# A change to a kernel

A Trainium2 kernel in raw Bass. Each change is traced through the code before it is run; then its result is given, and at the end why.

## The inputs

From the reference program:

~~~python
kernel_name = 'mk_seq_postln_d2_jaxref_r4_3b41f1'
~~~

The reference program's inputs, by name, type and shape:

~~~text
L0_attn_hidden_states: float32 [1, 4096, 256]
L0_attn_Wq: float32 [256, 256]
L0_attn_bq: float32 [256]
L0_attn_Wk: float32 [256, 256]
L0_attn_bk: float32 [256]
L0_attn_Wv: float32 [256, 256]
L0_attn_bv: float32 [256]
L0_ffn_Wg: float32 [256, 8]
L0_ffn_Wu: float32 [8, 256, 512]
L0_ffn_Wd: float32 [8, 512, 256]
L0_ffn_W1: float32 [256, 512]
L0_ffn_W2: float32 [512, 256]
L1_attn_Wk: float32 [256, 256]
L1_attn_Wv: float32 [256, 256]
L1_attn_Wr: float32 [256, 256]
L1_attn_Wo: float32 [256, 256]
L1_attn_time_decay: float32 [256]
L1_attn_time_first: float32 [256]
L1_attn_mixer_scale: float32 [256]
L1_attn_Wfc: float32 [1024, 256]
L1_attn_Wmlp: float32 [256, 1024]
L1_attn_mlp_scale: float32 [256]
L1_ffn_Wg: float32 [256, 8]
L1_ffn_bg: float32 [8]
L1_ffn_W1: float32 [8, 256, 1024]
L1_ffn_W2: float32 [8, 256, 1024]
L1_ffn_W3: float32 [8, 1024, 256]
~~~

## The kernel

This version passes the check below. Parts that the changes do not touch are left out, as marked.

~~~python
from contextlib import ExitStack
import concourse.bass as bass
from concourse import mybir
F32 = mybir.dt.float32
F32R = mybir.dt.float32r
I32 = mybir.dt.int32
U32 = mybir.dt.uint32
ALU = mybir.AluOpType
ACT = mybir.ActivationFunctionType
AX = mybir.AxisListType
P = 128
T = 4096
D = 256
KD = D // P
TT = T // P
GRP = 512
NGRP = T // GRP
# ... lines 18 to 24 left out
TERMS = ((0, 0), (0, 1), (1, 0))
# ... lines 26 to 31 left out
    def sb(self, name, shape, dt=F32):
        return self.ctx.enter_context(self.nc.sbuf_tensor(f"{self.tag}_{name}", shape, dt))
    def ps(self, name, shape, dt=F32):
        return self.ctx.enter_context(self.nc.psum_tensor(f"{self.tag}_{name}", shape, dt))
    def sem(self, name):
        sem = self.nc.alloc_semaphore(f"{self.tag}_{name}")
        taken.append(sem)
        return sem
# ... lines 40 to 45 left out
def project_qkv(nc, hsT, WqT, bq, WkT, bk, WvT, bv, qk_d, v_d):
    with ExitStack() as ctx:
        m = Mem(nc, ctx, "qkv")
        w = m.sb("w", [P, 3, KD, D])
        w_part = [m.sb(f"w_part{u}", [P, 3, KD, D], F32R) for u in range(2)]
# ... lines 51 to 67 left out
        w_high, w_low, x_high, x_low = (m.sem(a) for a in ("w_high", "w_low", "x_high", "x_low"))
        NW = 8 * 16
        block = ctx.enter_context(nc.Block())
        @block.sync
        def _(sp):
            for i, a in enumerate((WqT, WkT, WvT)):
                sp.dma_start(w[:, i], a.rearrange("(k p) n -> p k n", p=P)).then_inc(weights_in, 16)
            for i, a in enumerate((bq, bk)):
# ... lines 76 to 80 left out
            for i in range(0, NGRP // 2):
# ... lines 82 to 85 left out
        def _(act):
            act.wait_ge(weights_in, NW)
            act.wait_ge(scaled, 1)
            nc.scalar.copy(w_part[0][:, :, :, :], w[:, :, :, :]).then_inc(w_high, 1)
            def high_x(g, s):
# ... lines 91 to 93 left out
                nc.scalar.copy(x_part[s][0][:, :, :], x[s][:, :, :]).then_inc(x_high, 1)
# ... lines 95 to 102 left out
            def step(g, s):
                if exists(g + 1):
                    high_x(g + 1, 1 - s)
                if exists(g):
                    finish(g)
            skewed(-1, 0, step)
        @block.vector
        def _(dve):
            nc.vector.memset(v[:, :, :, :, HD:VW], 1.0).then_inc(ones_set, 1)
            dve.wait_ge(weights_in, NW)
            nc.vector.tensor_scalar(b_colq[:, 0, :], b_col[:, 0, :], 0.25, None, ALU.mult)
            nc.vector.tensor_copy(b_colq[:, 1, :], b_col[:, 1, :]).then_inc(scaled, 1)
            dve.wait_ge(w_high, 1)
            nc.vector.tensor_tensor(w_part[1][:, :, :, :], w[:, :, :, :], w_part[0][:, :, :, :].bitcast(F32),
                                    ALU.subtract).then_inc(w_low, 1)
            def low_x(g, s):
                dve.wait_ge(x_high, g + 1)
                nc.vector.tensor_tensor(x_part[s][1][:, :, :], x[s][:, :, :], x_part[s][0][:, :, :].bitcast(F32),
                                        ALU.subtract).then_inc(x_low, 1)
            def finish(i):
                for j in range(4):
# ... lines 124 to 128 left out
                    nc.vector.tensor_tensor(part[s][:, 1, :], whole[:, s, :], part[s][:, 0, :].bitcast(F32),
                                            ALU.subtract).then_inc(low_done, 1)
# ... lines 131 to 135 left out
            def step(g, s):
                if exists(g + 1):
                    low_x(g + 1, 1 - s)
                if exists(g):
                    finish(g)
            skewed(-1, 0, step)
        @block.tensor
        def _(pe):
            pe.wait_ge(w_low, 1)
            def project(i, s):
                pe.wait_ge(x_low, i + 1)
                products = [(k, *term) for k in range(KD) for term in TERMS]
                for j in range(4):
                    t, g = j // 2, j % 2
                    pe.wait_ge(whole_done, 4 * i + max(j - 1, 0))
                    for n, (k, wp, xp) in enumerate(products):
                        mm = nc.tensor.matmul(qk_ps[j % 2][:, :], w_part[wp][:, t, k, g * P:(g + 1) * P], x_part[s][xp][:, k, :],
                                              start=(n == 0), stop=(n == len(products) - 1))
                    mm.then_inc(qk_done, 1)
                    pe.wait_ge(v_copied, 4 * i + max(j - 1, 0))
                    for n, (k, xp, wp) in enumerate(products):
                        mm = nc.tensor.matmul(v_ps[j % 2][:, :], x_part[s][xp][:, k, j * P:(j + 1) * P], w_part[wp][:, 2, k, :],
                                              start=(n == 0), stop=(n == len(products) - 1))
# ... lines 159 to 161 left out
        def _(pool):
            dst = qk_d.rearrange("t h (g p) n -> p t h g n", p=P)
            pool.wait_ge(ones_set, 1)
            for i in range(0, NGRP):
# ... lines 166 to 174 left out
            pool.wait_ge(v_out, 16 * NGRP)
            for s in range(2):
                pool.wait_ge(part_out[s], 16 * 2 * NGRP)
def attend(nc, qk_d, v_d, ident, ctx_d, sums_d):
# ... lines 179 to 189 left out
    with ExitStack() as ctx:
# ... lines 191 to 250 left out
        def load_queries(eng, p, c):
            for a in range(2):
                for i, h in enumerate((0, 0, 1)):
# ... lines 254 to 262 left out
        def _(sp):
            def load_globals(p):
                for a in range(2):
                    for i, h in enumerate((0, 1, 0)):
# ... lines 267 to 270 left out
            def load_keys(p, c):
                for a in range(2):
                    for i, h in enumerate((0, 1, 0)):
# ... lines 274 to 306 left out
        def _(pe):
            seen = set()
            def maxima(p, n, part):
# ... lines 310 to 320 left out
                bank, b = m_ps[u % 2], p % 2
                if kind == "b":
                    nc.tensor.matmul(bank[:, 0:2 * LOCAL].rearrange("p (a n) -> p a n", a=2), q[b][0:MROW, x, :],
                                     local_and_global(b, x), start=True, stop=True).then_inc(m_done, 1)
                else:
                    l, stretch = (0, NBLK - 1)[x // 8], x % 8
                    nc.tensor.matmul(bank[:, :], q[b][0:MROW, l, :], k[b][0:MROW, stretch * 512:(stretch + 1) * 512],
# ... lines 328 to 461 left out
        def _(dve):
# ... lines 463 to 481 left out
            def close(p):
                dve.wait_ge(m_reduced, (p + 1) * UNITS)
                for i, l in enumerate((0, NBLK - 1)):
# ... lines 485 to 529 left out
        def _(pool):
            heads = ctx_d.rearrange("(a f) n -> a f n", a=2)
            sums = sums_d.rearrange("(a f) n -> a f n", a=2)
            def copy_globals(p):
# ... lines 534 to 542 left out
                for i, (rows, to, tile) in enumerate(copies):
# ... lines 544 to 583 left out
def skewed(first, last, step):
    for g in range(first, NGRP + last):
        step(g, g % 2)
def exists(g):
    return not isinstance(g, int) or 0 <= g < NGRP
class Norm:
    def __init__(self, nc, m, x, ready, out_d, ident=None, xT=None, also=()):
# ... lines 591 to 598 left out
        self.bank = [m.ps(f"turn{k}", [P, GRP]) for k in range(KD)] if xT is not None else None
# ... lines 600 to 620 left out
    def apply(self, dve, g, s):
# ... lines 622 to 628 left out
        for j in range(GT):
            self.nc.vector.tensor_scalar(self.y[s][:, j, :], self.x[s][:, j, :], self.mean_var[s][:, j, 0:1],
                                         self.inv[s][:, j:j + 1], ALU.subtract, ALU.mult).then_inc(self.normed, 1)
    def turn(self, pe, g, s):
        pe.wait_ge(self.normed, GT * (g + 1))
        for k in range(KD):
            if beyond(g, 0):
                pe.wait_ge(self.copied, KD * (g - 1) + k + 1)
            for j in range(GT):
                mm = self.nc.tensor.transpose(self.bank[k][:, j * P:(j + 1) * P], self.y[s][:, j, k * P:(k + 1) * P],
                                              self.ident[:, :])
            mm.then_inc(self.turned, 1)
    def copy(self, act, g, s):
        for k in range(KD):
            act.wait_ge(self.turned, KD * g + k + 1)
            self.nc.scalar.copy(self.xT[:, k, bass.ds(g * GRP, GRP)], self.bank[k][:, :]).then_inc(self.copied, 1)
# ... lines 645 to 648 left out
    def finish(self, sp):
        for s in range(2):
            sp.wait_ge(self.stored[s], 16 * len(self.outs) * NGRP // 2)
def merge_heads(nc, hs, ctx_d, sums_d, ident, out_d, xT):
    with ExitStack() as ctx:
# ... lines 654 to 672 left out
            def step(g, s):
                if exists(g + 2):
                    if beyond(g, -1):
                        sp.wait_ge(added, GT * (g + 1))
                    load(g + 2, s)
                if exists(g):
                    norm.store(sp, g, s)
# ... lines 680 to 692 left out
            def step(g, s):
                if exists(g + 1):
                    bring(g + 1, 1 - s)
                if exists(g - 1):
                    norm.turn(pe, g - 1, 1 - s)
# ... lines 698 to 714 left out
            def step(g, s):
                if exists(g + 1):
                    divide(g + 1, 1 - s)
                if exists(g):
                    norm.apply(dve, g, s)
                if exists(g + 1):
                    norm.stats(dve, g + 1, 1 - s)
# ... lines 722 to 724 left out
            def step(g, s):
                if beyond(g, 1):
                    pool.wait_ge(norm.normed, GT * (g - 1))
                for j in range(GT):
                    pool.wait_ge(multiplied, GT * g + j + 1)
                    nc.gpsimd.tensor_tensor(x[s][:, j, :], scaled[j][:, :], hidden[s][:, j, :], ALU.add).then_inc(added, 1)
            skewed(0, 0, step)
        @block.scalar
        def _(act):
            def step(g, s):
                if exists(g):
                    norm.root(act, g, s)
                if exists(g - 1):
                    norm.copy(act, g - 1, 1 - s)
            skewed(0, 1, step)
def last_norm(nc, sum_d, out_d):
    with ExitStack() as ctx:
# ... lines 742 to 748 left out
        x_in = [m.sem(f"x_in{g}") for g in range(NGRP)]
# ... lines 750 to 757 left out
        def _(sp):
            for g in range(0, NGRP, 2):
                fetch(sp, g)
            for g in range(NGRP):
                sp.wait_ge(normed, GT * (g + 1))
                sp.dma_start(token_rows(out_d, g), out[:, g * GT:(g + 1) * GT, :]).then_inc(stored, 16)
            sp.wait_ge(stored, 16 * NGRP)
        @block.vector
        def _(dve):
# ... lines 767 to 781 left out
            for g in range(NGRP):
                if g + 1 < NGRP:
# ... lines 784 to 786 left out
        def _(act):
            for g in range(1, NGRP, 2):
# ... lines 789 to 795 left out
            for g in range(NGRP):
                if g + 1 < NGRP:
# ... lines 798 to 802 left out
def route(nc, tag, xT, Wg, bg, ident, upto, capacity, weight, weight_d, pos, table, tile_expert, prefetch, shared=None):
# ... lines 804 to 807 left out
    RING = 2 * TT // BURSTS
    KF = shared[0].shape[1] // P if shared else 1
    with ExitStack() as ctx:
# ... lines 811 to 814 left out
        S = [P, E, TT]
        value, low, hit, cand = (m.sb(a, S) for a in ("value", "low", "hit", "cand"))
# ... lines 817 to 839 left out
        turn_ps = [m.ps(f"turn_ps{i}", [P, GRP]) for i in range(2)]
# ... lines 841 to 843 left out
        col_ps = [bank[:, :].rearrange("p (j c) -> p j c", j=GT) for bank in turn_ps]
# ... lines 845 to 857 left out
        w_in, h_done, h_ready, y_done, y_copied, summed = (m.sem(a) for a in (
            "w_in", "h_done", "h_ready", "y_done", "y_copied", "summed"))
        w_high, w_low, x_high, x_low, h_whole, h_high = (m.sem(a) for a in (
            "w_high", "w_low", "x_high", "x_low", "h_whole", "h_high"))
# ... lines 862 to 864 left out
        step, exp_in, exp_done, labels_in, counted = m.sem("step"), m.sem("exp_in"), m.sem("exp_done"), m.sem("labels_in"), m.sem("counted")
# ... lines 866 to 869 left out
        NQ = P // QG
        NW = 16 * (1 + NQ * (bg is not None))
# ... lines 872 to 874 left out
        def _(sp):
# ... lines 876 to 888 left out
            if shared:
                sp.dma_start(w1, shared[0].rearrange("(k p) f -> p k f", p=P)).then_inc(w_in, 16)
                sp.dma_start(w2, shared[1].rearrange("(k p) f -> p k f", p=P)).then_inc(w_in, 16)
                for s in range(2):
                    sp.wait_ge(w_low, s + 1)
                    sp.dma_start(y[s][:, :, :], scratch_rows(shared[2], s)).then_inc(x_in[s], 16)
                prefetch(sp)
                def step(g, s):
                    if g == 1:
                        store_weights()
                    if exists(g):
                        sp.wait_ge(summed, GT * (g + 1))
                        sp.dma_start(scratch_rows(shared[3], g), y[s][:, :, :]).then_inc(part_out[s], 16)
                    if exists(g + 2):
                        sp.wait_ge(part_out[s], 16 * (g // 2 + 1))
                        sp.sem_inc(passed, 1)
                        sp.dma_start(y[s][:, :, :], scratch_rows(shared[2], g + 2)).then_inc(x_in[s], 16)
                skewed(0, 0, step)
                for s in range(2):
                    sp.wait_ge(part_out[s], 16 * NGRP // 2)
                sp.wait_ge(weight_out, 16)
        @block.tensor
        def _(pe):
            pe.wait_ge(wg_in, NW)
            pe.wait_ge(cleared, 3)
            for r in range(NGRP // NQ):
# ... lines 915 to 920 left out
            for r in range(NGRP // NQ):
# ... lines 922 to 939 left out
            def up(g, s):
                products = [(k, *term) for k in range(KD) for term in TERMS]
                pe.wait_ge(x_low, g + 1)
                for f in range(KF):
                    if beyond(g, 0) or f > 1:
                        pe.wait_ge(h_whole, KF * g + f - 1)
                    for n, (k, wp, xp) in enumerate(products):
                        mm = nc.tensor.matmul(h_ps[f % 2][:, :], w1_part[wp][:, k, f * P:(f + 1) * P],
                                              x_part[s][xp][:, k, :], start=(n == 0), stop=(n == len(products) - 1))
                    mm.then_inc(h_done, 1)
            def down(g, s):
                products = [(f, *term) for f in range(KF) for term in TERMS]
                pe.wait_ge(h_ready, KF * (g + 1))
                for j in range(GT):
                    if beyond(g, 0) or j > 1:
                        pe.wait_ge(y_copied, GT * g + j - 1)
                    for n, (f, hp, wp) in enumerate(products):
                        mm = nc.tensor.matmul(y_ps[j % 2][:, :], h_part[s][hp][:, f, j * P:(j + 1) * P],
                                              w2_part[wp][:, f, :], start=(n == 0), stop=(n == len(products) - 1))
                    mm.then_inc(y_done, 1)
            def step(g, s, bursts=False):
                up(g, s)
                if bursts:
                    burst(2 * g - BURSTS, 0)
                down(g - 1, 1 - s)
                if bursts:
                    burst(2 * g - BURSTS + 1, 1)
            pe.wait_ge(logits_in, NGRP // NQ)
            if shared:
                pe.wait_ge(w_low, 2)
# ... lines 970 to 974 left out
                for i in range(2, NGRP // 2):
                    for s in range(2):
                        step(2 * i + s, s, bursts=True)
                down(NGRP - 1, 1)
# ... lines 979 to 986 left out
        def _(act):
            act.wait_ge(wg_in, NW)
            for r in range(NGRP // NQ):
                act.wait_ge(row_done, r + 1)
                if bg is None:
                    nc.scalar.copy(logit_row[r], row_ps[r][:, :]).then_inc(row_copied, 1)
# ... lines 993 to 995 left out
            def exponentials():
                act.wait_ge(exp_in, 1)
                if capacity is None:
                    nc.scalar.activation(expo[:, :, :], low[:, :, :], ACT.Exp).then_inc(exp_done, 1)
                else:
                    nc.scalar.activation(total[:, :], pick[:, :], ACT.Exp).then_inc(exp_done, 1)
            def high_x(g, s):
                if beyond(g, 1):
                    act.wait_ge(h_done, KF * (g - 1))
                nc.scalar.copy(x_part[s][0][:, :, :], xT[:, :, bass.ds(g * GRP, GRP)]).then_inc(x_high, 1)
            def hide(g, s):
                if beyond(g, 1):
                    act.wait_ge(y_done, GT * (g - 1))
                for f in range(KF):
# ... lines 1010 to 1014 left out
                    nc.scalar.copy(h_part[s][0][:, f, :], whole[:, f % 2, :]).then_inc(h_high, 1)
            def take(g, s):
                for j in range(GT):
# ... lines 1018 to 1020 left out
                    nc.scalar.copy(product[:, j, :], y_ps[j % 2][:, :]).then_inc(y_copied, 1)
            def step(g, s):
                if exists(g + 1):
                    high_x(g + 1, 1 - s)
                if exists(g):
                    hide(g, s)
                if exists(g - 1):
                    take(g - 1, 1 - s)
            if shared:
                act.wait_ge(w_in, 32)
                nc.scalar.copy(w1_part[0][:, :, :], w1).then_inc(w_high, 1)
                nc.scalar.copy(w2_part[0][:, :, :], w2).then_inc(w_high, 1)
# ... lines 1033 to 1037 left out
        def _(pool):
            nc.gpsimd.iota(counts_i[:, :], pattern=[[1, P]], base=0, channel_multiplier=0).then_inc(iotas, 1)
            nc.gpsimd.iota(tokens_i[:, :].rearrange("p (g j) -> p g j", j=GT), pattern=[[GRP, NGRP], [1, GT]], base=0,
# ... lines 1041 to 1046 left out
            def low_x(g, s):
                pool.wait_ge(x_high, g + 1)
                nc.gpsimd.tensor_tensor(x_part[s][1][:, :, :], xT[:, :, bass.ds(g * GRP, GRP)],
                                        x_part[s][0][:, :, :].bitcast(F32), ALU.subtract).then_inc(x_low, 1)
            def low_h(g, s):
                for f in range(KF):
                    pool.wait_ge(h_high, KF * g + f + 1)
                    nc.gpsimd.tensor_tensor(h_part[s][1][:, f, :], whole[:, f % 2, :],
                                            h_part[s][0][:, f, :].bitcast(F32), ALU.subtract).then_inc(h_ready, 1)
            def step(g, s):
                if exists(g + 1):
                    low_x(g + 1, 1 - s)
                if exists(g):
                    low_h(g, s)
                if exists(g - 1):
                    add(g - 1, 1 - s)
            if shared:
                for i, (a, of) in enumerate(((w1_part, w1), (w2_part, w2))):
                    pool.wait_ge(w_high, i + 1)
                    nc.gpsimd.tensor_tensor(a[1][:, :, :], of, a[0][:, :, :].bitcast(F32),
                                            ALU.subtract).then_inc(w_low, 1)
                skewed(-1, 1, step)
        @block.vector
        def _(dve):
# ... lines 1071 to 1082 left out
            for r in range(NGRP // NQ):
# ... lines 1084 to 1094 left out
            for r in range(NGRP // NQ):
# ... lines 1096 to 1098 left out
            dve.wait_ge(logits_in, NGRP // NQ)
            if capacity is None:
                settle(nc.vector.tensor_reduce(top[0][:, :], over_experts(value), AX.X, ALU.max))
                nc.vector.tensor_tensor(low[:, :, :], value[:, :, :], to_experts(top[0][:, :]), ALU.subtract).then_inc(exp_in, 1)
# ... lines 1103 to 1106 left out
            for a in range(2):
                src = value if a == 0 else low
# ... lines 1109 to 1114 left out
                if a == 0:
                    settle(nc.vector.scalar_tensor_tensor(low[:, :, :], one[0][:, :, :], -BIG, value[:, :, :], ALU.mult, ALU.add))
# ... lines 1117 to 1122 left out
            else:
                nc.vector.tensor_tensor(pick[:, :], top[1][:, :], top[0][:, :], ALU.subtract).then_inc(exp_in, 1)
# ... lines 1125 to 1134 left out
            settle(nc.vector.tensor_tensor(place[:, :, :], upto_tile[:, :, :], tile_sum[:, :, :], ALU.subtract))
            settle(nc.vector.tensor_tensor(place[:, :, :], cum_ps, place[:, :, :], ALU.add))
            if capacity is None:
# ... lines 1138 to 1142 left out
                settle(nc.vector.tensor_tensor(base[:, :], end[:, :], tiles[:, :], ALU.subtract))
# ... lines 1144 to 1193 left out
def experts_gelu(nc, x_d, wu, wd, w_in, ident, table, tile_expert, weight_d, sum_d):
# ... lines 1195 to 1198 left out
    with ExitStack() as ctx:
# ... lines 1200 to 1242 left out
        def _(pe):
# ... lines 1244 to 1249 left out
            def up(n, s):
# ... lines 1251 to 1254 left out
                for i, (k, (xp, wp)) in enumerate((k, t) for k in range(KD) for t in TERMS):
                    mm = nc.tensor.matmul(h_ps[s][:, :], xT[s][xp][:, k * P:(k + 1) * P],
                                          wu_part[wp][:, k, bass.ds(e, 1), :].rearrange("p e f -> p (e f)"),
# ... lines 1258 to 1281 left out
            pe.wait_ge(w_in, 16 * (KD + KF))
# ... lines 1283 to 1296 left out
        def _(act):
            act.wait_ge(w_in, 16 * (KD + KF))
            for k, es in wu_pieces:
                nc.scalar.copy(wu_part[0][:, k, es, :], wu[:, k, es, :]).then_inc(wu_high, 1)
            for i in range(0, NT // 2):
                for s in range(2):
# ... lines 1303 to 1308 left out
                    nc.scalar.copy(hT[s][:, :], t_ps[s][:, :]).then_inc(hT_ready, 1)
        @block.vector
        def _(dve):
            def take_x(n, s):
# ... lines 1313 to 1317 left out
                nc.vector.tensor_tensor(xT[s][1][:, :], x_ps[:, :], xT[s][0][:, :].bitcast(F32),
                                        ALU.subtract).then_inc(xT_ready, 1)
# ... lines 1320 to 1325 left out
            for i, (k, es) in enumerate(wu_pieces):
                dve.wait_ge(wu_high, i + 1)
                nc.vector.tensor_tensor(wu_part[1][:, k, es, :], wu[:, k, es, :], wu_part[0][:, k, es, :].bitcast(F32),
                                        ALU.subtract).then_inc(wu_low, 1)
# ... lines 1330 to 1337 left out
def load_expert(sp, e, s, W1, W2, W3, w12, w3, w_in):
    ex = bass.ds(e, 1)
    for a, W in enumerate((W1, W2)):
        sp.dma_start(w12[s][:, a, :, :], W[ex].rearrange("e (k p) f -> p (e k) f", p=P)).then_inc(w_in[s], 16)
    sp.dma_start(w3[s][:, :, :], W3[ex].rearrange("e (k p) f -> p (e k) f", p=P)).then_inc(w_in[s], 16)
def experts_silu(nc, x_d, W1, W2, W3, w12, w3, w_in, ident, table, weight_d, capacity, sum_d):
# ... lines 1344 to 1348 left out
    AHEAD, RING = 2, 4
    with ExitStack() as ctx:
# ... lines 1351 to 1383 left out
        def _(sp):
            for i in range(0, E // 2 - 1):
                for s in range(2):
                    sp.wait_ge(y_done, CT * (2 * i + s + 1))
                    load_expert(sp, 2 * i + s + 2, s, W1, W2, W3, w12, w3, w_in)
# ... lines 1389 to 1424 left out
        def _(pe):
# ... lines 1426 to 1433 left out
            def up(e, s, f):
# ... lines 1435 to 1437 left out
                for u in (2 * f, 2 * f + 1):
# ... lines 1439 to 1441 left out
                    for a in range(2):
                        for i, (k, (wp, xp)) in enumerate((k, t) for k in range(KD) for t in TERMS):
                            mm = nc.tensor.matmul(h_ps[u % 2][a][:, :], w12_part[f % RING][wp][:, a, k, :],
                                                  xT[s][xp][:, k, rows], start=(i == 0), stop=(i == 3 * KD - 1))
                    mm.then_inc(h_done, 1)
            def down(e, s):
                pe.wait_ge(w3_low, KF * (e + 1))
                pe.wait_ge(h_low, UNITS * (e + 1))
                for j in range(CT):
                    if beyond(e, 0) or j > 1:
                        pe.wait_ge(y_ready, CT * e + j - 1)
                    for i, (f, (hp, wp)) in enumerate((f, t) for f in range(KF) for t in TERMS):
                        mm = nc.tensor.matmul(y_ps[(s + j) % 2][:, :], h_part[hp][:, f, j * P:(j + 1) * P], w3_part[wp][:, f, :],
# ... lines 1455 to 1469 left out
        def _(act):
            def high_w12(e, s, f):
                if f == 0:
                    act.wait_ge(w_in[s], 48 * (e // 2 + 1))
                if beyond(e, 0) or f >= RING:
                    act.wait_ge(h_done, 2 * (KF * e + f - RING + 1))
                nc.scalar.copy(w12_part[f % RING][0][:, :, :, :], w12[s][:, :, :, f * P:(f + 1) * P]).then_inc(w12_high, 1)
            def high_x(e, s, j):
# ... lines 1478 to 1480 left out
                nc.scalar.copy(xT[s][0][:, :, j * P:(j + 1) * P], x_ps[(s + j) % 2][:, :, :]).then_inc(x_high, 1)
# ... lines 1482 to 1490 left out
            def back(e, s, f):
                if f == 0 and beyond(e, 0):
                    act.wait_ge(y_done, CT * e)
                nc.scalar.copy(w3_part[0][:, f, :], w3[s][:, f, :]).then_inc(w3_high, 1)
                for half in range(2):
                    act.wait_ge(h_ready, UNITS * e + 2 * f + half + 1)
                    nc.scalar.copy(h_part[0][:, f, half * HALF:(half + 1) * HALF], h[half][:, :]).then_inc(h_high, 1)
# ... lines 1498 to 1513 left out
        def _(dve):
            def low_w12(e, s, f):
                dve.wait_ge(w12_high, KF * e + f + 1)
                high, low = (w12_part[f % RING][j][:, :, :, :] for j in range(2))
                nc.vector.tensor_tensor(low, w12[s][:, :, :, f * P:(f + 1) * P], high.bitcast(F32),
                                        ALU.subtract).then_inc(w12_low, 1)
            def low_x(e, s, j):
                dve.wait_ge(x_high, CT * e + j + 1)
                cols = slice(j * P, (j + 1) * P)
                nc.vector.tensor_tensor(xT[s][1][:, :, cols], x_ps[(s + j) % 2][:, :, :], xT[s][0][:, :, cols].bitcast(F32),
                                        ALU.subtract).then_inc(x_low, 1)
# ... lines 1525 to 1533 left out
            def back(e, s, f):
                dve.wait_ge(w3_high, KF * e + f + 1)
                nc.vector.tensor_tensor(w3_part[1][:, f, :], w3[s][:, f, :], w3_part[0][:, f, :].bitcast(F32),
                                        ALU.subtract).then_inc(w3_low, 1)
                for half in range(2):
                    dve.wait_ge(h_high, UNITS * e + 2 * f + half + 1)
                    rows = slice(half * HALF, (half + 1) * HALF)
                    nc.vector.tensor_tensor(h_part[1][:, f, rows], h[half][:, :], h_part[0][:, f, rows].bitcast(F32),
                                            ALU.subtract).then_inc(h_low, 1)
# ... lines 1543 to 1545 left out
                    front(e, s, f, more)
                    back(e, s, f)
                    if more and f <= CT:
                        low_x(e + 1, 1 - s, f - 1)
                if more:
                    front(e + 1, 1 - s, 0, True)
                dve.wait_ge(share_in[s], 16 * CT * (e // 2 + 1))
                for j in range(CT):
                    b = (s + j) % 2
                    dve.wait_ge(y_done, CT * e + j + 1)
                    if e > 0:
                        dve.wait_ge(y_out, 16 * (CT * (e - 1) + j + 1))
                    n = e * CT + j
                    nc.vector.tensor_scalar(y[j][:, :], y_ps[b][:, :], share[:, n:n + 1], None, ALU.mult).then_inc(y_ready, 1)
            nc.vector.memset(share[:, :], 0.0).then_inc(share_set, 1)
            for f in range(AHEAD):
                low_w12(0, 0, f)
            for j in range(CT):
                low_x(0, 0, j)
            front(0, 0, 0, True)
            experts(dve, work)
def mix_tokens(nc, part_d, ident, WkT, WvT, WrT, WoT, decay, first_share, scale, x, share, xT2):
    BS = 3
    with ExitStack() as ctx:
        m = Mem(nc, ctx, "mix")
        w = m.sb("w", [P, 3, KD, D])
        wo = m.sb("wo", [P, KD, D])
        scale_row = m.sb("scale_row", [P, D])
        td, tf, e1, ew, eu = (m.sb(a, [P, KD]) for a in ("td", "tf", "e1", "ew", "eu"))
        base = [m.sb(f"base{i}", [P, GT, D]) for i in range(BS)]
        part = m.sb("part", [P, TT, 6])
        mean_var = m.sb("mean_var", [P, TT, 2])
        root, inv = (m.sb(a, [P, NGRP, 2, GT]) for a in ("root", "inv"))
        shift, total, mean_square = (m.sb(a, [P, TT]) for a in ("shift", "total", "mean_square"))
# ... lines 1580 to 1586 stand in the diff
        z = [m.sb(f"z{i}", [P, KD, GRP]) for i in range(2)]
        k_ps, r_ps = m.ps("k_ps", [P, GRP]), m.ps("r_ps", [P, GRP])
        v_ps = [m.ps(f"v_ps{c}", [P, GRP]) for c in range(KD)]
        o_ps = [m.ps(f"o_ps{i}", [P, D]) for i in range(2)]
        turn_ps = [m.ps(f"turn_ps{k}", [P, GRP]) for k in range(KD)]
        w_in, wo_ready, e1_done, shares_done, k_done, v_done, r_done, k_copied, r_ready = (m.sem(a) for a in (
            "w_in", "wo_ready", "e1_done", "shares_done", "k_done", "v_done", "r_done", "k_copied", "r_ready"))
        carried, cleared, kv_done, scanned, wkv_done, z_done, o_done, added, paired = (m.sem(a) for a in (
            "carried", "cleared", "kv_done", "scanned", "wkv_done", "z_done", "o_done", "added", "paired"))
# ... lines 1596 to 1601 stand in the diff
        def tokens(g):
            return range(g * GT, (g + 1) * GT)
        def columns(a, g):
            return a[:, g * GT:(g + 1) * GT]
        @block.sync
        def _(sp):
            def load(g):
                if g >= BS:
                    sp.wait_ge(n1_done, GT * (g - BS + 1))
                    sp.wait_ge(normed, GT * (g - BS + 1))
                sp.dma_start(base[g % BS][:, :, :], scratch_rows(part_d, g)).then_inc(base_in[g % BS], 16)
            load(0)
            for i, a in enumerate((WkT, WvT, WrT)):
                sp.dma_start(w[:, i], a.rearrange("(k p) n -> p k n", p=P)).then_inc(w_in, 16)
            load(1)
            sp.dma_start(wo[:, :, :], WoT.rearrange("(k p) n -> p k n", p=P)).then_inc(w_in, 16)
            sp.dma_start(scale_row[:, :], row(scale).broadcast_to([P, D])).then_inc(w_in, 16)
            for k in range(KD):
                for a, b in ((td, decay), (tf, first_share)):
                    sp.dma_start(a[:, k:k + 1], b[k * P:(k + 1) * P].rearrange("(p a) -> p a", a=1)).then_inc(w_in, 16)
            for g in range(2, NGRP):
# ... lines 1623 to 1629 stand in the diff
        @block.tensor
        def _(pe):
            def turn1(g, k):
                pe.wait_ge(n1_done, GT * (g + 1))
                if g > 0:
                    pe.wait_ge(copied1, KD * (g - 1) + k + 1)
                if g > 2:
                    pe.wait_ge(copied2, KD * (g - 3) + k + 1)
                for j in range(GT):
                    mm = nc.tensor.transpose(turn_ps[k][:, j * P:(j + 1) * P], n1[g % 2][:, j, k * P:(k + 1) * P], ident[:, :])
                mm.then_inc(turned1, 1)
            def turn2(g, k):
                pe.wait_ge(added, GT * (g + 1))
                pe.wait_ge(copied1, KD * min(g + 2, NGRP - 1) + k + 1)
                if g > 0:
                    pe.wait_ge(copied2, KD * (g - 1) + k + 1)
                for j in range(GT):
                    mm = nc.tensor.transpose(turn_ps[k][:, j * P:(j + 1) * P], x2[g % 2][:, j, k * P:(k + 1) * P], ident[:, :])
# ... lines 1648 to 1662 stand in the diff
                for j in range(GT):
                    if g > 0 or j > 1:
                        pe.wait_ge(added, GT * g + j - 1)
                    for k in range(KD):
                        mm = nc.tensor.matmul(o_ps[j % 2][:, :], z[g % 2][:, k, j * P:(j + 1) * P], wo[:, k, :],
                                              start=(k == 0), stop=(k == KD - 1))
                    mm.then_inc(o_done, 1)
            def step(g):
                if exists(g - 1):
                    turn2(g - 1, 0)
                if exists(g + 1):
                    for i in range(3):
                        project(g + 1, 0, i)
                if exists(g - 1):
                    turn2(g - 1, 1)
                if exists(g):
                    mix(g)
                if exists(g + 1):
                    project(g + 1, 1, 0)
                    project(g + 1, 1, 1)
                if exists(g + 2):
                    for k in range(KD):
# ... lines 1685 to 1693 stand in the diff
            def deviations(g):
                act.wait_ge(aggregated, GT * (g + 1))
                var = mean_var[:, g * GT:(g + 1) * GT, 1:2].rearrange("p g a -> p (g a)")
                nc.scalar.activation(root[:, g, 0, :], var, ACT.Sqrt, bias=eps[:, 0:1]).then_inc(std_done, 1)
                nc.scalar.activation(root[:, g, 1, :], var, ACT.Sqrt, bias=eps[:, 1:2], scale=1.0 + RMS_EPS).then_inc(std_done, 1)
            def norm1(g):
                act.wait_ge(shift_done, g + 1)
                if g > 1:
                    act.wait_ge(turned1, KD * (g - 1))
                for j, t in enumerate(tokens(g)):
                    nc.scalar.activation(n1[g % 2][:, j, :], base[g % BS][:, j, :], ACT.Identity, bias=shift[:, t:t + 1],
                                         scale=inv[:, g, 1, j:j + 1]).then_inc(n1_done, 1)
            def squares(g, js):
                for j in js:
                    t = g * GT + j
                    act.wait_ge(added, t + 1)
                    if t > 1:
                        act.wait_ge(squared, t - 1)
# ... lines 1712 to 1721 stand in the diff
            def key(g, c):
                act.wait_ge(k_done, KD * g + c + 1)
                if g > 0:
                    act.wait_ge(kv_done, KD * (g - 1) + c + 1)
                nc.scalar.copy(k_sb[c][:, :], k_ps[:, :]).then_inc(k_copied, 1)
            def gate(g, c):
                act.wait_ge(r_done, KD * g + c + 1)
                if g > 0:
                    act.wait_ge(z_done, KD * (g - 1) + c + 1)
                nc.scalar.activation(r_sb[c][:, :], r_ps[:, :], ACT.Sigmoid).then_inc(r_ready, 1)
            def step(g):
                if exists(g - 1):
                    copy2(g - 1, 0)
                if exists(g + 1):
                    key(g + 1, 0)
                if exists(g + 2):
                    deviations(g + 2)
                    norm1(g + 2)
                if exists(g + 1):
                    gate(g + 1, 0)
                if exists(g - 1):
                    copy2(g - 1, 1)
                if exists(g):
                    squares(g, range(2))
                if exists(g + 1):
                    key(g + 1, 1)
                if exists(g):
                    squares(g, range(2, GT))
                if exists(g + 2):
                    for k in range(KD):
                        copy1(g + 2, k)
                if exists(g + 1):
                    gate(g + 1, 1)
# ... lines 1755 to 1760 stand in the diff
            nc.scalar.activation(ew[:, :], e1[:, :], ACT.Exp, scale=-1.0).then_inc(shares_done, 1)
            for g in range(-1, NGRP + 1):
                step(g)
        @block.vector
        def _(dve):
            def stats(g):
                dve.wait_ge(base_in[g % BS], 16 * (g // BS + 1))
                for j, t in enumerate(tokens(g)):
                    nc.vector.bn_stats(part[:, t, :], base[g % BS][:, j, :]).then_inc(parted, 1)
                for t in tokens(g):
                    dve.wait_ge(parted, t + 1)
                    nc.vector.bn_aggr(mean_var[:, t, :], part[:, t, :]).then_inc(aggregated, 1)
            def inverses(g):
                dve.wait_ge(std_done, 2 * (g + 1))
                nc.vector.reciprocal(inv[:, g, :, :], root[:, g, :, :]).then_inc(inv_done, 1)
                dve.wait_ge(inv_done, g + 1)
                mean = mean_var[:, g * GT:(g + 1) * GT, 0:1].rearrange("p g a -> p (g a)")
                nc.vector.scalar_tensor_tensor(columns(shift, g), mean, -1.0, inv[:, g, 1, :], ALU.mult, ALU.mult
                                               ).then_inc(shift_done, 1)
            def normalised(g):
                for j, t in enumerate(tokens(g)):
                    nc.vector.tensor_scalar(x[:, t, :], base[g % BS][:, j, :], mean_var[:, t, 0:1], inv[:, g, 0, j:j + 1],
                                            ALU.subtract, ALU.mult).then_inc(normed, 1)
            def scan(g, c):
                n = KD * g + c + 1
                own, other = state[c][g % 2], state[c][1 - g % 2]
                dve.wait_ge(k_copied, n)
                dve.wait_ge(v_done, n)
                nc.vector.tensor_tensor(kv[c][:, :], k_sb[c][:, :], v_ps[c][:, :], ALU.mult).then_inc(kv_done, 1)
                if g > 0:
                    dve.wait_ge(scanned, n - KD)
                    nc.vector.tensor_copy(own[:, 0:1], other[:, GRP:GRP + 1]).then_inc(carried, 1)
                    dve.wait_ge(carried, n - KD)
# ... lines 1794 to 1825 left out
            def step(g):
                if exists(g + 2):
                    stats(g + 2)
                if exists(g + 1):
                    scan(g + 1, 0)
                if exists(g + 2):
                    inverses(g + 2)
                if exists(g):
                    add(g, (0,))
                if exists(g + 1):
                    weigh(g + 1, 0)
                if exists(g):
                    add(g, (1,))
                if exists(g + 1):
                    gated(g + 1, 0)
                if exists(g):
                    add(g, (2, 3))
                if exists(g + 2):
                    normalised(g + 2)
                if exists(g + 1):
                    scan(g + 1, 1)
                    weigh(g + 1, 1)
                    gated(g + 1, 1)
                if exists(g - 1):
                    shares(g - 1)
# ... lines 1851 to 1855 left out
            dve.wait_ge(w_in, NW)
# ... lines 1857 to 1861 left out
            for g in range(-1, NGRP + 1):
                step(g)
def mix_channels(nc, nT, x, share, WfcT, WmlpT, scale, ident, out_d, sum_d):
    F = WfcT.shape[1]
    KF = F // P
    with ExitStack() as ctx:
# ... lines 1868 to 1880 left out
        w_high, w_low, n_high, n_low, h_high, h_low = (m.sem(a) for a in (
            "w_high", "w_low", "n_high", "n_low", "h_high", "h_low"))
        h_low_v = m.sem("h_low_v")
        y_ps = [m.ps(f"y_ps{i}", [P, D]) for i in range(2)]
        w_in, wm_ready, h_done, leaked, h_ready, y_done, paired, summed, halved = (m.sem(a) for a in (
            "w_in", "wm_ready", "h_done", "leaked", "h_ready", "y_done", "paired", "summed", "halved"))
        norm = Norm(nc, m, out, summed, out_d, ident, nT, also=(sum_d,))
# ... lines 1888 to 1894 left out
        def _(sp):
            sp.dma_start(wf[:, :, :], WfcT.rearrange("(k p) n -> p k n", p=P)).then_inc(w_in, 16)
            sp.dma_start(wm[:, :, :], WmlpT.rearrange("(k p) n -> p k n", p=P)).then_inc(w_in, 16)
            sp.dma_start(scale_row[:, :], row(scale).broadcast_to([P, D])).then_inc(w_in, 16)
# ... lines 1899 to 1901 left out
        def _(pe):
            def up(g, s, f):
# ... lines 1904 to 1907 left out
                for i, (k, (wp, np_)) in enumerate((k, t) for k in range(KD) for t in TERMS):
                    mm = nc.tensor.matmul(h_ps[f % 4][:, :], wf_part[wp][:, k, f * P:(f + 1) * P],
                                          n_part[s][np_][:, k, :], start=(i == 0), stop=(i == 3 * KD - 1))
                mm.then_inc(h_done, 1)
            def down(g, s):
                for f in (KF - 1, KF - 2):
                    wait_low(pe, g, f)
                for j in range(GT):
                    if not isinstance(g, int) or GT * g + j > 1:
                        pe.wait_ge(summed, GT * g + j - 1)
                    for i, (f, (hp, wp)) in enumerate((f, t) for f in range(KF) for t in TERMS):
                        mm = nc.tensor.matmul(y_ps[j % 2][:, :], h_part[hp][:, f, j * P:(j + 1) * P], wm_part[wp][:, f, :],
                                              start=(i == 0), stop=(i == 3 * KF - 1))
                    mm.then_inc(y_done, 1)
            pe.wait_ge(w_low, 2)
            def step(g, s):
                if exists(g):
                    for f in range(1, KF):
                        up(g, s, f)
                if exists(g + 1):
                    up(g + 1, 1 - s, 0)
                if exists(g - 2):
                    norm.turn(pe, g - 2, s)
                if exists(g):
                    down(g, s)
            skewed(-1, 2, step)
        @block.scalar
        def _(act):
            act.wait_ge(w_in, 48)
            nc.scalar.copy(wf_part[0][:, :, :], wf[:, :, :]).then_inc(w_high, 1)
            act.wait_ge(wm_ready, 1)
            nc.scalar.copy(wm_part[0][:, :, :], wm[:, :, :]).then_inc(w_high, 1)
            def high_n(g, s):
                if beyond(g, 1):
                    act.wait_ge(h_done, KF * (g - 1))
                nc.scalar.copy(n_part[s][0][:, :, :], nT[:, :, bass.ds(g * GRP, GRP)]).then_inc(n_high, 1)
# ... lines 1944 to 1953 left out
            def step(g, s):
                if exists(g):
                    for f in range(1, KF + 1):
                        if f < KF:
                            halve(g, f)
                        if f > 1:
                            square(g, f - 1)
                if exists(g + 1):
                    halve(g + 1, 0)
                    square(g + 1, 0)
                if exists(g - 1):
                    norm.root(act, g - 1, 1 - s)
                if exists(g + 2):
                    high_n(g + 2, s)
                if exists(g - 2):
                    norm.copy(act, g - 2, s)
            skewed(-2, 2, step)
        @block.gpsimd
        def _(pool):
            def step(g, s):
                for f in [f for f in range(KF) if f % 4 != 3]:
                    pool.wait_ge(h_high, KF * g + f + 1)
                    nc.gpsimd.tensor_tensor(h_part[1][:, f, :], h[f % 4][:, :], h_part[0][:, f, :].bitcast(F32),
                                            ALU.subtract).then_inc(h_low, 1)
            skewed(0, 0, step)
        @block.vector
        def _(dve):
            norm.begin()
            dve.wait_ge(w_in, 48)
# ... lines 1983 to 1985 left out
            for i, (part, whole) in enumerate(((wf_part, wf), (wm_part, wm))):
                dve.wait_ge(w_high, i + 1)
                nc.vector.tensor_tensor(part[1][:, :, :], whole[:, :, :], part[0][:, :, :].bitcast(F32),
                                        ALU.subtract).then_inc(w_low, 1)
            def low_n(g, s):
                dve.wait_ge(n_high, g + 1)
                nc.vector.tensor_tensor(n_part[s][1][:, :, :], nT[:, :, bass.ds(g * GRP, GRP)],
                                        n_part[s][0][:, :, :].bitcast(F32), ALU.subtract).then_inc(n_low, 1)
# ... lines 1994 to 1998 left out
            def high_h(g, f):
# ... lines 2000 to 2003 left out
                if f % 4 == 3:
                    dve.wait_ge(h_high, KF * g + f + 1)
                    nc.vector.tensor_tensor(h_part[1][:, f, :], h[f % 4][:, :], h_part[0][:, f, :].bitcast(F32),
                                            ALU.subtract).then_inc(h_low_v, 1)
# ... lines 2008 to 2015 left out
            def step(g, s):
                if exists(g):
                    high_h(g, 0)
                    for f in range(1, KF + 1):
                        if f < KF:
                            leak(g, f)
                        if f > 1:
                            high_h(g, f - 1)
                if exists(g + 1):
                    leak(g + 1, 0)
                if exists(g - 1):
                    norm.stats(dve, g - 1, 1 - s)
                    norm.apply(dve, g - 1, 1 - s)
                if exists(g + 2):
                    low_n(g + 2, s)
                if exists(g):
                    add(g, s)
            skewed(-2, 1, step)
def network(nc, hidden, hidden_T, Wq, bq, Wk, bk, Wv, bv, gate0, up0, down0, shared1, shared2,
# ... lines 2035 to 2047 left out
    with ExitStack() as ctx:
# ... lines 2049 to 2065 left out
        with ExitStack() as layer:
            m0 = Mem(nc, layer, "layer0")
            wu, wd = m0.sb("wu", [P, KD, E, up0.shape[2]]), m0.sb("wd", [P, up0.shape[2] // P, E, D])
            w_in = m0.sem("w_in")
            def prefetch0(sp):
                for to, of in ((wu, up0), (wd, down0)):
                    for k in range(to.shape[1]):
                        sp.dma_start(to[:, k, :, :], of[:, k * P:(k + 1) * P, :].rearrange("e p f -> p e f")).then_inc(w_in, 16)
# ... lines 2074 to 2078 left out
            experts_gelu(nc, rows[0], wu, wd, w_in, ident, table0, tile_expert, pair_weight[0], part)
# ... lines 2080 to 2088 left out
        with ExitStack() as layer:
# ... lines 2090 to 2092 left out
            w_in = [m1.sem(f"w_in{i}") for i in range(2)]
            def prefetch1(sp):
                for e in range(2):
                    load_expert(sp, e, e, w1, w2, w3, w12, w3_in, w_in)
            route(nc, "route1", xT, gate1, gate1_bias, ident, upto, CAPACITY, weight, pair_weight[1], pos, table1, None, prefetch1)
            experts_silu(nc, rows[1], w1, w2, w3, w12, w3_in, w_in, ident, table1, pair_weight[1], CAPACITY, summed)
        last_norm(nc, summed, out)
def kernel(**inputs):
# ... lines 2101 to 2119 left out
    named = {f"in_{i}_dram": a for i, a in enumerate(arrays)}
# ... lines 2121 to 2126 left out
~~~

## The check

Each version is built for the chip and then run in the instruction-level simulator with its race detector on. The run must end, and the outputs must be finite and agree with the reference within bounds. A version can fail by a data race, a semaphore race, a deadlock, NaN or inf, wrong values, a read of memory that it has not written, or a refusal by the build. The simulator fills memory that was never written with NaN and refuses most reads of bytes that still belong to an earlier tile.

## Change 1, to the kernel above

~~~diff
--- before.py
+++ after.py
@@ -1580,7 +1580,9 @@
         x2 = [m.sb(f"x2{i}", [P, GT, D]) for i in range(2)]
         square = [m.sb(f"square{i}", [P, D]) for i in range(2)]
         n1 = [m.sb(f"n1{i}", [P, GT, D]) for i in range(2)]
-        nT = [m.sb(f"nT{i}", [P, KD, GRP]) for i in range(2)]
+        nT = [[m.sb(f"nT{i}{u}", [P, KD, GRP], F32R) for u in range(2)] for i in range(2)]
+        nT_whole = m.sb("nT_whole", [P, KD, GRP])
+        w_part = [m.sb(f"w_part{u}", [P, 3, KD, D], F32R) for u in range(2)]
         eps = m.sb("eps", [P, 2])
         k_sb, r_sb, kv, wkv = ([m.sb(f"{a}{c}", [P, GRP]) for c in range(KD)] for a in ("k_sb", "r_sb", "kv", "wkv"))
         state = [[m.sb(f"state{c}{i}", [P, GRP + 1]) for i in range(2)] for c in range(KD)]
@@ -1596,6 +1598,7 @@
         eps_set, parted, aggregated, std_done, inv_done, shift_done, normed, n1_done, turned1, copied1 = (m.sem(a) for a in (
             "eps_set", "parted", "aggregated", "std_done", "inv_done", "shift_done", "normed", "n1_done", "turned1", "copied1"))
         squared, meant, turned2, copied2 = (m.sem(a) for a in ("squared", "meant", "turned2", "copied2"))
+        nT_high, nT_low, w_high, w_low = m.sem("nT_high"), m.sem("nT_low"), m.sem("w_high"), m.sem("w_low")
         base_in = [m.sem(f"base_in{i}") for i in range(BS)]
         NW = 16 * (5 + 2 * KD)
         block = ctx.enter_context(nc.Block())
@@ -1623,7 +1626,23 @@
                 load(g)
         @block.gpsimd
         def _(pool):
+            def low(g):
+                for k in range(KD):
+                    pool.wait_ge(copied1, KD * g + k + 1)
+                    if g > 1:
+                        pool.wait_ge(r_done, KD * (g - 1))
+                    nc.gpsimd.tensor_copy(nT[g % 2][0][:, k, :], nT_whole[:, k, :]).then_inc(nT_high, 1)
+                    pool.wait_ge(nT_high, KD * g + k + 1)
+                    nc.gpsimd.tensor_tensor(nT[g % 2][1][:, k, :], nT_whole[:, k, :], nT[g % 2][0][:, k, :].bitcast(F32),
+                                            ALU.subtract).then_inc(nT_low, 1)
+            pool.wait_ge(w_high, 1)
+            nc.gpsimd.tensor_tensor(w_part[1][:, :, :, :], w[:, :, :, :], w_part[0][:, :, :, :].bitcast(F32),
+                                    ALU.subtract).then_inc(w_low, 1)
+            low(0)
+            low(1)
             for g in range(NGRP):
+                if exists(g + 2):
+                    low(g + 2)
                 for j, t in enumerate(tokens(g)):
                     pool.wait_ge(added, t + 1)
                     nc.gpsimd.tensor_tensor(x[:, t, :], x[:, t, :], x2[g % 2][:, j, :], ALU.add).then_inc(paired, 1)
@@ -1648,15 +1667,16 @@
                 mm.then_inc(turned2, 1)
             def project(g, c, i):
                 if c == 0 and i == 0:
-                    pe.wait_ge(copied1, KD * (g + 1))
+                    pe.wait_ge(nT_low, KD * (g + 1))
                 bank, done, used = ((k_ps, k_done, k_copied), (v_ps[c], v_done, kv_done), (r_ps, r_done, r_ready))[i]
                 if i != 1:
                     pe.wait_ge(used, KD * g + c)
                 elif g > 0:
                     pe.wait_ge(used, KD * (g - 1) + c + 1)
-                for k in range(KD):
-                    mm = nc.tensor.matmul(bank[:, :], w[:, i, k, c * P:(c + 1) * P], nT[g % 2][:, k, :],
-                                          start=(k == 0), stop=(k == KD - 1))
+                products = [(k, *term) for k in range(KD) for term in TERMS]
+                for n, (k, wp, xp) in enumerate(products):
+                    mm = nc.tensor.matmul(bank[:, :], w_part[wp][:, i, k, c * P:(c + 1) * P], nT[g % 2][xp][:, k, :],
+                                          start=(n == 0), stop=(n == len(products) - 1))
                 mm.then_inc(done, 1)
             def mix(g):
                 pe.wait_ge(z_done, KD * (g + 1))
@@ -1685,9 +1705,10 @@
                         turn1(g + 2, k)
                 if exists(g + 1):
                     project(g + 1, 1, 2)
-            pe.wait_ge(w_in, NW)
+            step(-2)
+            pe.wait_ge(w_low, 1)
             pe.wait_ge(wo_ready, 1)
-            for g in range(-2, NGRP + 1):
+            for g in range(-1, NGRP + 1):
                 step(g)
         @block.scalar
         def _(act):
@@ -1712,10 +1733,10 @@
                     nc.scalar.activation(square[j % 2][:, :], x2[g % 2][:, j, :], ACT.Square,
                                          accum_out=total[:, t:t + 1]).then_inc(squared, 1)
             def copy1(g, k):
-                if g > 1:
-                    act.wait_ge(r_done, KD * (g - 1))
+                if g > 0:
+                    act.wait_ge(nT_low, KD * (g - 1) + k + 1)
                 act.wait_ge(turned1, KD * g + k + 1)
-                nc.scalar.copy(nT[g % 2][:, k, :], turn_ps[k][:, :]).then_inc(copied1, 1)
+                nc.scalar.copy(nT_whole[:, k, :], turn_ps[k][:, :]).then_inc(copied1, 1)
             def copy2(g, k):
                 act.wait_ge(turned2, KD * g + k + 1)
                 nc.scalar.copy(xT2[:, k, g * GRP:(g + 1) * GRP], turn_ps[k][:, :]).then_inc(copied2, 1)
@@ -1755,6 +1776,7 @@
             act.wait_ge(eps_set, 1)
             step(-2)
             act.wait_ge(w_in, NW)
+            nc.scalar.copy(w_part[0][:, :, :, :], w[:, :, :, :]).then_inc(w_high, 1)
             nc.scalar.activation(e1[:, :], td[:, :], ACT.Exp).then_inc(e1_done, 1)
             nc.scalar.activation(eu[:, :], tf[:, :], ACT.Exp)
             act.wait_ge(e1_done, 1)
~~~

### Trace

1. Hunks in diff order.
- Allocation: `nT` goes from two fp32 tiles to 2×2 F32R tiles `[P, KD, GRP]`. New are one `nT_whole` (fp32) and two `w_part` (F32R, `[P, 3, KD, D]`).
- Semaphores: `nT_high`, `nT_low`, `w_high`, `w_low` are added.
- gpsimd: `low(g)` is defined. The queue waits `w_high`, subtracts for `w_part[1]`, runs `low(0)` and `low(1)`, then runs `low(g + 2)` ahead of the `paired` adds of group g.
- tensor, `project`: the wait moves from `copied1` to `nT_low`, with six products over `w_part` and `nT[g % 2][xp]`.
- tensor, start: `step(-2)` now precedes `w_low` and `wo_ready`; the `w_in` wait goes and the loop starts at -1.
- scalar, `copy1`: it writes `nT_whole` after `nT_low`; the `r_done` wait goes.
- scalar, start: a copy into `w_part[0]` after `w_in`, incrementing `w_high`.

2. Space. `nT` grows from 2×4096 = 8192 B to 16384 B, `nT_whole` adds 4096 B and `w_part` adds 2×6144 = 12288 B. Growth is 24576 B per partition. The printed tiles of the phase are: `w` 6144, `wo` 2048, `scale_row` 1024, `td` and its four companions 40, `base` 12288, `part` 768, `mean_var` 256, `root`/`inv` 512, the three `[P, TT]` tiles 384, `x2` 8192, `square` 2048, `n1` 8192, `eps` 8, `k_sb`/`r_sb`/`kv`/`wkv` 16384, `state` 8208, `z` 8192. These sum to 74688. With 32768 for the new `nT`, `nT_whole` and `w_part` the phase holds 107456 B. `x` and `xT2` at 32768 each bring 172992. The Trainium skill's SBUF page gives about 208 KiB usable, 212992 B, so roughly 40000 B remain for `ident`, `share` and whatever the omitted lines of `network` keep alive. The full total cannot be formed; the printed part leaves wide room.

3. Weights. Does anyone read `w` or `w_part` too early? ACT runs `act.wait_ge(w_in, NW)`, then writes `w_part[0]` and raises `w_high` to 1. Pool runs `pool.wait_ge(w_high, 1)`, so its reads of both `w` and `w_part[0]` follow. It raises `w_low`, and PE's `pe.wait_ge(w_low, 1)` stands before the first `project`, in `step(-1)`. Both halves are ordered through that chain. Removing PE's `w_in` wait exposes only `wo`, whose reads in `mix` stand behind `wo_ready`. Closed.

4. Does `step(-2)` on PE touch anything unready? With g = -2 the only true guard is `exists(g + 2)`, giving `turn1(0, 0)` and `turn1(0, 1)`. They wait `n1_done` ≥ 4 and read `n1[0]` and `ident`. `ident` is a parameter that no `w_in` transfer fills, so that wait never protected it. Closed.

5. `nT_whole` is a single buffer: can group g overwrite group g-1 while Pool reads it? `copy1(g, k)` waits `nT_low` ≥ KD*(g-1)+k+1. For g = 1, k = 0 that is 1, raised by the subtract of (0, 0). The earlier `tensor_copy` read of the same slice completed before that subtract, because of `pool.wait_ge(nT_high, KD * g + k + 1)`. For g = 7, k = 1 it is 14, the subtract of (6, 1). Pool's read waits `copied1` ≥ KD*g+k+1, that is 1, 2, 3 up to 16, matching ACT's order. Closed both ways.

6. Pool to Pool. The GPSIMD page warns that consecutive Pool instructions are not a barrier between cores. The subtract reads `nT[g % 2][0]` written by the copy just before; the `nT_high` wait covers it with values 1..16. The subtract for `w_part[1]` reads what ACT wrote. Closed.

7. Slots of `nT`. `low(2)` rewrites slot 0 after `r_done` ≥ 2. Group 0's projections run in order (0,0), (0,1), (0,2), (1,0), (1,1), (1,2), and the last is the second `r_done`. The TensorE page says matmuls complete in program order, so every reader of slot 0 is finished. `low(7)` waits 12 = 2*6, groups 0..5 done. Pool's own former reads of `nT[0][0]` precede too, since PE waited `nT_low` ≥ 2 before them. The forward direction is `pe.wait_ge(nT_low, KD * (g + 1))`: 2 for group 0, 16 for group 7. Closed.

8. Deadlock at the start. ACT `step(-2)` reaches `copy1(0, k)`, with no `nT_low` wait at g = 0; it needs `turned1` 1 and 2, which PE gives before any weight wait. ACT then writes `w_high`; Pool does `w_low`, then `low(0)` with `copied1` = 2, giving `nT_low` = 2. PE `step(-1)` runs `project(0, ...)`. `low(1)` blocks at `copied1` ≥ 3, which needs ACT's `copy1(1, 0)`: `nT_low` ≥ 1 holds, and `turned1` ≥ 3 comes from `turn1(1, 0)`, which waits only `n1_done` and `copied1` ≥ 1. PE's `project(0, 1, 0)` before it needs `k_copied` ≥ 1, and ACT does `key(0, 0)` first in `step(-1)`. No cycle.

9. Deadlock in the middle. At g = 3 Pool runs `low(5)` before the adds for group 3. `low(5)` needs `copied1` ≥ 11 and `r_done` ≥ 8. ACT's `copy1(5, 0)` comes in `step(3)` after `squares(3, ...)`, which need `added` up to 16. Could DVE's `add(3)` need `paired` of group 3? It writes `x2[1]`, whose former contents are group 1, and Pool finished that group two trips earlier. Lines of `add` are left out, but group 3's `paired` itself waits `added`, so a wait there on group 3 would have been circular already. Group 2's adds are also done before `low(5)`. `copy1(5, 0)` also needs `nT_low` ≥ 9, from `low(4)`, done in trip 2. `r_done` ≥ 8 is group 3's projection, in PE `step(2)`. PE `step(3)` needs `nT_low` ≥ 10 for `project(4)`, again `low(4)`. That call's own needs, `copy1(4)` in ACT `step(2)` and `r_done` ≥ 6, lie earlier. Does the deferred `paired` hold up `turn2`? It waits `added`, `copied1` and `copied2`, not `paired`. No cycle.

10. Tail. At g = 6 and 7 `exists(g + 2)` is false, so Pool only adds. `turn2` waits `copied1` at most 16, and ACT still makes 16 increments. Closed.

11. Operands. Pool touches SBUF only. Its `tensor_copy` to F32R is a form of producer not seen in the printed code, which has ScalarE copies and Pool subtracts writing F32R. If it rounds to F32R as those outputs are meant to, high plus low restores the value and TERMS drops only low×low. The Trainium skill does not say how such a copy rounds. Matmul shapes are 128×128 against 128×512, one 2 KiB bank, with `start` at n = 0 and `stop` at n = 5. Stationary part `wp` pairs with moving part `xp` over the same k. PSUM remains eight banks.

12. Semaphores. Each new one has one incrementing engine and monotone thresholds. Four more are allocated; whether the total fits depends on omitted release lines.

13. Weighing. No ordering fault was found. The riskiest access is the overwrite of the single `nT_whole`, closed by `act.wait_ge(nT_low, KD * (g - 1) + k + 1)`. Residual doubt lies in the Pool copy to F32R and in unseen space and semaphore totals. The forecast is a pass.

Verdict before the run: it passes the check (chance of passing: 82 in 100).

### Result

The version passed the check. It also gave the right result on a Trainium2 chip.

## Why change 1 passed

A near version deadlocked:

~~~text
DeadlockException: Deadlock detected!
simulate(): machine quiescent with 26 timeline(s) still parked — deadlock:
  core 0 I-19268: parked on SemWait { wait: SyncWait { sync_type: semaphore, id: 125, ant_name: Some("mix_n1_done"), wait_mode: sem_ge_imm, wait_value: Some(8), wait_reg: None }, receive_overhead_ns: 0 }
  core 0 I-19282: parked on SemWait { wait: SyncWait { sync_type: semaphore, id: 134, ant_name: Some("mix_w_high"), wait_mode: sem_ge_imm, wait_value: Some(1), wait_reg: None }, receive_overhead_ns: 35 }
[cut]
~~~

From that version to this one:

~~~diff
--- before.py
+++ after.py
@@ -1706,7 +1706,8 @@
                 if exists(g + 1):
                     project(g + 1, 1, 2)
+            step(-2)
             pe.wait_ge(w_low, 1)
             pe.wait_ge(wo_ready, 1)
-            for g in range(-2, NGRP + 1):
+            for g in range(-1, NGRP + 1):
                 step(g)
         @block.scalar
~~~

The easiest place to break was the start of the tensor queue. ACT runs `step(-2)` before its new `nc.scalar.copy(w_part[0][:, :, :, :], w[:, :, :, :]).then_inc(w_high, 1)`. That trip includes `copy1(0, k)`, which waits `turned1`, so PE must run `turn1(0, k)` first. PE's `step(-2)` stands ahead of `pe.wait_ge(w_low, 1)`, so `turned1` reaches 2, ACT moves on, and Pool gets `w_high` and raises `w_low`.

The near version differs only there: its loop began at -2, behind `pe.wait_ge(w_low, 1)`. PE then waited for Pool, Pool for ACT's `w_high`, and ACT for PE's `turned1`. The message prints a wait on `mix_w_high` for 1, likely Pool's `pool.wait_ge(w_high, 1)`. The printed `mix_n1_done` wait for 8 is likely SP's `load(4)`, starved because ACT gave only 4 in `norm1(0)`. The cut message shows neither PE's nor ACT's wait.

The rule comes from the code: each queue issues its waits in program order, so a wait placed before work that its own incrementer needs closes a cycle. The buffers hold too: `act.wait_ge(nT_low, KD * (g - 1) + k + 1)` guards the single `nT_whole`, and `r_done` guards the slots of `nT`.

The trace in hindsight. The forecast was right. Step 8 decided it: `copy1(0, k)` "needs `turned1` 1 and 2, which PE gives before any weight wait", exactly what the near version lacked. Steps 5 and 7 closed the buffer reuse, and their counts 14, 2 and 12 recompute; step 2's 107456 and 172992 also hold. Step 9 rested partly on the left-out lines of `add`, step 2 on unseen tiles of `network`, and step 12 on unseen releases; the passing run settles that these cause no failure here. It also settles step 11's doubt: with Pool's `tensor_copy` into F32R the outputs stay right, in the simulator and, by the reported run, on the chip.

To carry over. When a weight split across engines is added to a pipelined start, follow the chain from the new wait back through each queue's program order, and check that any prologue work its producer waits for is issued before that wait.
